# A change to a kernel

A Trainium2 kernel in raw Bass. Each change is traced through the code before it is run; then its result is given, and at the end why.

## The inputs

From the reference program:

~~~python
kernel_name = 'mk_adaln_ffn_d1_seqx_r4_1af548'
~~~

The reference program's inputs, by name, type and shape:

~~~text
x: float32 [64, 64, 256]
cond_1024: float32 [64, 256]
L0_cond_gate_w: float32 [768, 4]
L0_cond_gate_b: float32 [4]
L0_cond_time_w: float32 [256, 8]
L0_cond_time_b: float32 [8]
L0_cond_ew1: float32 [4, 256, 1024]
L0_cond_eb1: float32 [4, 1024]
L0_cond_ew2: float32 [4, 1024, 256]
L0_cond_eb2: float32 [4, 256]
L0_cond_sw1: float32 [256, 1024]
L0_cond_sb1: float32 [1024]
L0_cond_sw2: float32 [1024, 256]
L0_cond_sb2: float32 [256]
L0_ffn_index_b: int32 [512]
L0_ffn_index_t: int32 [512]
L0_ffn_sw1: float32 [128, 256]
L0_ffn_sb1: float32 [128]
L0_ffn_sw2: float32 [128, 256]
L0_ffn_sb2: float32 [128]
L0_ffn_sw3: float32 [256, 128]
L0_ffn_sb3: float32 [256]
L0_ffn_s_ln_g: float32 [128]
L0_ffn_s_ln_b: float32 [128]
L0_ffn_sg_w: float32 [1, 256]
L0_ffn_sg_b: float32 [1]
L0_ffn_eg_w: float32 [8, 256]
L0_ffn_eg_b: float32 [8]
L0_ffn_exp_bias: float32 [8]
L0_ffn_ew1: float32 [8, 128, 256]
L0_ffn_eb1: float32 [8, 128]
L0_ffn_ew2: float32 [8, 128, 256]
L0_ffn_eb2: float32 [8, 128]
L0_ffn_ew3: float32 [8, 256, 128]
L0_ffn_eb3: float32 [8, 256]
L0_ffn_sel_ln_g: float32 [128]
L0_ffn_sel_ln_b: float32 [128]
~~~

## The kernel

This version passes the check below. Parts that the changes do not touch are left out, as marked.

~~~python
from contextlib import ExitStack, contextmanager
import concourse.bass as bass
from concourse import mybir
F32 = mybir.dt.float32
F16 = mybir.dt.float16
I32 = mybir.dt.int32
ACT = mybir.ActivationFunctionType
ALU = mybir.AluOpType
AX = mybir.AxisListType
P = 128
NB, NT, D = 64, 64, 256
TOK = NB * NT
H = 1024
E, SH = 4, 4
DB, HB = D // P, H // P
HEAD = NT // 3
HP = HEAD + (NT - 2 * HEAD)
WS = 1024.0
# ... lines 19 to 31 left out
NSLOT = -(-(NR * SLOTS + sum(LEAD)) // 4) * 4
# ... lines 33 to 36 left out
XC = TOK + SEG + 2
WE = 8192
FE, FH, M = 8, 128, 512
MG = M // P
EPS = 1e-5
ROUND = 12582912.0
NJ = FE + 1
# ... lines 44 to 49 left out
FC = 512
NQ = TOK // FC
NH = 2 * NQ
# ... lines 53 to 56 left out
def program(nc, a):
    with ExitStack() as ctx:
        def sb(name, shape, dt=F32):
            return ctx.enter_context(nc.sbuf_tensor(name, shape, dt))
        def sem(name):
            return ctx.enter_context(nc.semaphore(name))
        W = sb("W", [P, (E + 1) * WE], F16)
        X = sb("X", [P, 2 * DB, XC], F16)
        acc = sb("acc", [P, DB, COLS])
        hbuf = sb("hbuf", [P, 2, 2, HB, CH], F16)
        h32 = sb("h32", [P, 4, 2 * CH])
        xs = sb("xs", [P, 2, 2 * DB, CH], F16)
        ytmp = sb("ytmp", [P, 2, DB, CH])
        ident = sb("ident", [P, P])
        onesm = sb("onesm", [P, P])
        tri = sb("tri", [P, P])
        stage = sb("stage", [P, 2, 1024])
        F0 = sb("F0", [P, 1024], F16)
        V0 = sb("V0", [P, 2, D], F16)
        w3e = sb("w3e", [P, FE, D])
# ... lines 77 to 79 left out
        vals = sb("vals", [P, MG, 4], F16)
# ... lines 81 to 86 left out
        fb1 = sb("fb1", [P, NJ])
        fb2 = sb("fb2", [P, NJ])
        gam = sb("gam", [P, 2])
# ... lines 90 to 98 left out
        xtok = X[:, :, 1:1 + TOK].rearrange("p k (b t) -> p k b t", t=NT)
# ... lines 100 to 110 left out
        oh16 = prep[:, MX:MX + MG * MX // 2].bitcast(F16).rearrange("p (g s) -> p g s", g=MG)
# ... lines 112 to 122 left out
        w30, vg, ce8w = f0w[:, 0:D], f0w[:, D:2 * D], f0w[0:FE, D:2 * D]
        late = [acc[:, 1, q * CB * BS:(q + 1) * CB * BS] for q in range(12, 15)]
        b3e, betrep, mean0, b3s = late[0][0:FE, 0:D], late[1][:, 0:P], late[1][:, P:2 * P], late[2][:, 0:D]
# ... lines 126 to 129 left out
        betm = xsw[:, 4 * NSLOT:4 * NSLOT + 2 * FE * FE].bitcast(F32).rearrange("p (e f) -> p e f", f=FE)
        yw = ytmp[:, :, :, :].rearrange("p a b c -> p (a b c)")
        lhs = yw[:, 0:260].bitcast(F16).rearrange("p (u k c) -> p u k c", u=2, k=2)
# ... lines 133 to 136 left out
        ps1 = [ctx.enter_context(nc.psum_tensor(f"ps_hidden{j}", [P, 512], F32)) for j in range(4)]
        psy2 = ctx.enter_context(nc.psum_tensor("ps_out", [P, 2, 512], F32))
        psy = [psy2[:, j, :] for j in range(2)]
        psg = ctx.enter_context(nc.psum_tensor("ps_small", [P, 512], F32))
        pst = ctx.enter_context(nc.psum_tensor("ps_turn", [P, 512], F32))
        zeros = hbuf[:, 0, 0, 0:2, :].rearrange("p h c -> p (h c)")
        def w1(e, part, db, hb):
            return W[:, bass.ds(e * WE + (part * 2048 + db * 1024 + hb * P), P)]
        def w2(e, part, hb, db):
            return W[:, bass.ds(e * WE + (4096 + part * 2048 + hb * D + db * P), P)]
        def fw(part, which, db):
            at = (part * 2 + which) * 2 * P + db * P
# ... lines 149 to 246 left out
        SW = W32[:, 0:E * WE // 2]
        def take(base, lo, shape, dt=F32):
            n = 1
            for s in shape:
                n *= s
            words = n if dt is not F16 else n // 2
            v = base[:, lo:lo + words]
            if dt is not F32:
                v = v.bitcast(dt)
            names = "abc"[:len(shape)]
            if len(shape) == 1:
                return v
            return v.rearrange(f"p ({' '.join(names)}) -> p {' '.join(names)}",
                               **{c: s for c, s in zip(names, shape)})
        GC = NJ * P
        CR, GR = 3, 6
        chl = take(SW, 0, [CR, 2 * DB, FC], F16)
        ghl = take(SW, 3072, [GR, 2, FC], F16)
        s32 = take(SW, 6144, [2, FC])
        g32 = take(SW, 7168, [2, FC])
        sq = take(SW, 8192, [2, FC])
# ... lines 268 to 273 stand in the diff
        gcg32 = take(hw, 2 * GC, [GC])
        sqg = h32[:, :, :].rearrange("p a b -> p (a b)")[:, 0:GC]
        xw = X[:, :, :].bitcast(F32)
        moe, moe2, xg = yw[:, 0:D], yw[:, D:2 * D], yw[:, 2 * D:3 * D]
        ce8 = yw[0:FE, 3 * D:4 * D]
        stf = stage[:, :, :].rearrange("p a b -> p (a b)")
        ctab = stf[0:1, 0:MX].bitcast(I32)
        rwr = take(stf, 640, [DB, 9])
        rb = stf[:, 668:677]
        eb = stf[:, 680:688]
        io8 = stf[:, 690:698]
        fb2s = stf[:, 700:701]
        rlg = stf[:, 712:721]
        rsg = stf[:, 724:733]
        rsel = stf[:, 736:744]
        rcand = stf[:, 748:756]
        roh = stf[:, 760:768]
        rm = stf[:, 772:782]
        rse = stf[:, 790:798]
        rstdg = stf[:, 800:800 + NJ]
        tmg = stf[:, 812:812 + NJ]
        rstd = stf[:, 836:836 + NQ * MG]
        tms = stf[:, 868:868 + 2 * MG]
        qms = stf[:, 876:876 + 2 * MG]
        sums2 = stf[:, 884:884 + NQ * MG]
# ... lines 299 to 304 stand in the diff
        misc_in, w3s_in, ce8_in, xg_in = sem("misc_in"), sem("w3s_in"), sem("ce8_in"), sem("xg_in")
        x_rows_in = [sem(f"x_rows_in{q}") for q in range(NQ)]
        const2_ready = sem("const2_ready")
        c_hi, c_lo = sem("c_hi"), sem("c_lo")
        s_ready, g_made, g_hi, g_ready = sem("s_ready"), sem("g_made"), sem("g_hi"), sem("g_ready")
        c_done, sq_ready = sem("c_done"), sem("sq_ready")
# ... lines 311 to 316 stand in the diff
        score_ready, diff_ready, mix_ready = sem("score_ready"), sem("diff_ready"), sem("mix_ready")
        hot2_ready, hot_turned, hot_taken, pick_mm = (sem("hot2_ready"), sem("hot_turned"), sem("hot_taken"),
                                                      sem("pick_mm"))
# ... lines 320 to 326 stand in the diff
        def product(which, j):
            n = (j + 1) // 2
            c = (j - SETS[n][0] + which * 2) * P
            return ps1[2 + n % 2][:, c:c + P]
        def centre_bank(n):
            return (ps1[3][:, :], ps1[2][:, :], psy[0][:, 0:P])[n]
        def last_bank(j):
            bank = (ps1[3][:, :], ps1[2][:, :], psy[0], pst[:, :], psg[:, :])[j // 2]
            return bank[:, j % 2 * D:(j % 2 + 1) * D]
        def row_bank(k, n):
            pair = (ps1[0], ps1[1]) if k in (5, 7) else (pst, psg)
            return pair[n // 2][:, n % 2 * D:(n % 2 + 1) * D]
        def fwg(j, which, db):
# ... lines 340 to 343 left out
        def halves(k, part):
            return chl[:, k % CR, part * DB:(part + 1) * DB, :].rearrange("p d (b t) -> p d b t", t=NT)
# ... lines 346 to 354 left out
        def stage2_loads(sp):
            def rows_in(j):
                s = (NPIECE + j) % 2
                if j < 2:
                    sp.wait_ge(r_split, NPIECE - 1 + j)
                else:
                    sp.wait_ge(xc_out[s], 16 * (j // 2))
                sp.dma_start(stage[:, s, :].rearrange("p (n d) -> p n d", d=D),
                             a["xR"][j * FC:(j + 1) * FC, :].rearrange("(n p) d -> p n d", p=P)) \
                    .then_inc(xc_in[s], 16)
            def rows_out(j):
                s = (NPIECE + j) % 2
                sp.wait_ge(xc_made, j + 1)
                sp.dma_start(a["xc"][j], stage[:, s, :]).then_inc(xc_out[s], 16)
            rows_in(0)
            for j in range(1, NQ):
                rows_in(j)
                rows_out(j - 1)
            rows_out(NQ - 1)
            for s in range(2):
                sp.wait_ge(xc_out[s], 16 * (NQ // 2))
            sp.wait_ge(key_ready, 1)
            sp.dma_start(a["keys"].rearrange("(g p) -> p g", p=P), f4[:, 8, :],
                         allow_slow_non_contiguous=True).then_inc(key_out, 16)
            sp.wait_ge(key_out, 16)
            sp.dma_start(keyrow, a["keys"].partition_broadcast(P)).then_inc(key_in, 16)
            sp.wait_ge(rows_ready, 1)
            sp.dma_start(a["gcols"].rearrange("(g p) -> p g", p=P), gcol,
                         allow_slow_non_contiguous=True).then_inc(gcol_out, 16)
            sp.wait_ge(gcol_out, 16)
            sp.dma_start(ctab, a["gcols"].unsqueeze(0)).then_inc(misc_in, 16)
            for dst, src in ((rwr, a["rw"]), (rb, a["rb"].partition_broadcast(P)),
                             (eb, a["eb"].partition_broadcast(P))):
                sp.dma_start(dst, src).then_inc(misc_in, 16)
            sp.wait_ge(ce8_out, 16)
            sp.wait_ge(summed_all, 1)
            for k in range(NQ):
                if k == NQ - 1:
                    sp.wait_ge(late_done, 2)
                sp.dma_start(xw[:, :, k * D:(k + 1) * D],
                             a["xc"][k].rearrange("p (n d) -> p n d", d=D)).then_inc(x_rows_in[k], 16)
                if k == 1:
                    sp.dma_start(fwr, a["fw"]).then_inc(fwr_in, 16)
                    sp.dma_start(w3s, a["w3t"][:, 0:D]).then_inc(w3s_in, 16)
                    sp.dma_start(ce8, a["ce8"]).then_inc(ce8_in, 16)
            out = a["out"].rearrange("(k n p) d -> p k n d", p=P, n=MG)
            for k in range(NQ):
                for h in range(2):
# ... lines 403 to 408 stand in the diff
                if k == NQ - 1:
                    act.wait_ge(late_done, 2)
                if k >= CR:
                    act.wait_ge(ab_done[1], k - CR + 1)
                nc.scalar.activation(halves(k, 0), summed(k), ACT.Copy).then_inc(c_hi, 1)
            def silu(k):
                act.wait_ge(ab_done[0], k + 1)
                if k >= 2:
                    act.wait_ge(g_made, k - 1)
                nc.scalar.activation(s32[:, k % 2, :], ps1[0][:, :], ACT.Silu,
                                     bias=fb1[:, 0:1], scale=1.0 / WS).then_inc(s_ready, 1)
            def square(k):
                act.wait_ge(c_done, k + 1)
                for n in range(MG):
                    i = nc.scalar.activation(sq[:, k % 2, n * P:(n + 1) * P], psy[k % 2][:, n * P:(n + 1) * P],
                                             ACT.Square, accum_out=sums2[:, k * MG + n:k * MG + n + 1])
                i.then_inc(sq_ready, 1)
            def g_high(k):
# ... lines 427 to 429 left out
                nc.scalar.activation(ghl[:, k % GR, 0, :], g32[:, k % 2, :], ACT.Copy,
                                     scale=1.0 / WS).then_inc(g_hi, 1)
            def gsilu(g, n):
                act.wait_ge(gab_done, g * 5 + (n + 1))
                for j in range(SETS[n][0], SETS[n][0] + SETS[n][1]):
                    i = nc.scalar.activation(sg[:, j * P:(j + 1) * P], product(0, j), ACT.Silu,
                                             bias=fb1[:, j:j + 1])
                i.then_inc(gs_ready, 1)
            def score(g):
                act.wait_ge(logit_ready, g + 1)
                nc.scalar.activation(rsg, rlg, ACT.Sigmoid).then_inc(score_ready, 1)
            def mix(g):
                act.wait_ge(diff_ready, g + 1)
# ... lines 443 to 452 stand in the diff
                act.wait_ge(sq_ready, 2 * q + 6)
                two = slice((2 * q + 4) * MG, (2 * q + 6) * MG)
                nc.scalar.activation(roots2[:, two], sums2[:, two], ACT.Sqrt, bias=epss,
                                     scale=WS * WS / FH).then_inc(root_made, 1)
            def groot(g):
                act.wait_ge(gvar_taken, g + 1)
                nc.scalar.activation(tmg, tmg, ACT.Sqrt).then_inc(groot_made, 1)
            act.wait_ge(misc_in, 4 * 16)
            cols = [act.alloc_register(f"act_column{j}") for j in range(16)]
            act.wait_ge(summed_all, 1)
            c_high(0)
            c_high(1)
            for at in range(P - ACOLS, P, 16):
                act.load(cols, ctab[0:1, at:at + 16])
                for j, x in enumerate(cols):
                    col = act.snap(x, min_val=0, max_val=COLS - 1)
                    i = nc.scalar.activation(cgT[:, :, at + j:at + j + 1], column(col), ACT.Copy)
            i.then_inc(cg_act, 1)
            for k in range(NQ):
                silu(k)
                if k + 2 < NQ:
# ... lines 474 to 483 left out
                    gsilu(0, 3)
                if k == 7:
                    mix(0)
                    gsilu(0, 4)
            root(0)
            square(NQ - 1)
            gcentre(0, 0)
            gcentre(0, 1)
            root(1)
            gcentre(0, 2)
            groot(0)
            def group(g):
                for n in range(5):
# ... lines 497 to 502 stand in the diff
            groups_of(act, group)
        def stage2_pe(pe, output_late):
            pe.wait_ge(const2_ready, 1)
            def first(k):
                pe.wait_ge(c_hi, k + 1)
                for which in range(2):
                    if k >= 1:
                        pe.wait_ge((s_ready, g_made)[which], k)
                    n = 0
                    for xp, wp in ((0, 0), (0, 1), (1, 0)):
                        if which == 0 and xp == 1:
                            pe.wait_ge(c_lo, k + 1)
                        for db in range(DB):
                            mm = pe.matmul(ps1[which][:, :], fw(wp, which, db), chl[:, k % CR, 2 * xp + db, :],
                                           start=(n == 0), stop=(n == 5))
                            n += 1
                    mm.then_inc(ab_done[which], 1)
            def centre(k):
# ... lines 521 to 525 left out
                for n in range(MG):
                    for part in range(2):
                        mm = pe.matmul(psy[k % 2][:, n * P:(n + 1) * P], ghl[:, k % GR, part, n * P:(n + 1) * P], Cm,
                                       start=(part == 0), stop=(part == 1))
                mm.then_inc(c_done, 1)
            def second(k):
                if k >= 6:
                    pe.wait_ge(row_done, 2 * (k - 1))
                elif k == 5:
                    pe.wait_ge(g_made, NQ)
                elif k >= 1:
                    pe.wait_ge(row_done, 2 * k)
                for n in range(MG):
                    for i, (gp, vp) in enumerate(((0, 0), (0, 1), (1, 0))):
                        mm = pe.matmul(row_bank(k, n), ghl[:, k % GR, gp, n * P:(n + 1) * P], V0[:, vp, :],
                                       start=(i == 0), stop=(i == 2))
                mm.then_inc(u_done, 1)
            def router(g):
                pe.wait_ge(cg_pool, g + 1)
                pe.wait_ge(cg_act, 1)
                for db in range(DB):
                    pe.matmul(ps1[2][:, P:P + 9], cgT[:, db, :], rwr[:, db, :],
                              start=(db == 0), stop=(db == DB - 1))
            def gfirst(g, s):
                if s >= 2:
                    pe.wait_ge(gg_made, g * 5 + (s - 1))
                for j in range(SETS[s][0], SETS[s][0] + SETS[s][1]):
                    for which in range(2):
                        for db in range(DB):
                            mm = pe.matmul(product(which, j), fwg(j, which, db), cgT[:, db, :],
                                           start=(db == 0), stop=(db == DB - 1))
                mm.then_inc(gab_done, 1)
            def turn_hot(g):
                pe.wait_ge(hot2_ready, g + 1)
                pe.wait_ge(gg_made, g * 5 + 4)
                pe.transpose(ps1[3][0:FE, 0:P], roh, ident[:, :]).then_inc(hot_turned, 1)
            def gcentre(g, n):
                pe.wait_ge(gg_made, g * 5 + (4, 5, 5)[n])
                if n == 0:
                    pe.wait_ge(hot_taken, g + 1)
                if n == 2:
                    pe.wait_ge(sq_ready, NQ)
                j0, m = PARTS[n]
                pe.matmul(centre_bank(n), Cm32, gg[:, j0 * P:(j0 + m) * P], start=True,
# ... lines 570 to 594 stand in the diff
                first(k)
                if k == 6:
                    pe.wait_ge(fwr_in, 16)
                    router(0)
                    gfirst(0, 0)
                    gfirst(0, 1)
                centre(k - 1)
                if k >= 4:
                    second(k - 4)
                if k == 6:
# ... lines 605 to 612 stand in the diff
            for n in range(3):
                gcentre(0, n)
            pe.wait_ge(w3s_in, 16)
            pe.wait_ge(ce8_in, 16)
            pick(0)
            second(6)
            second(7)
            gvariance(0)
            gsecond(0)
            def group(g):
                pe.wait_ge(moe_ready, g)
                router(g)
                for s in range(5):
                    gfirst(g, s)
                turn_hot(g)
# ... lines 628 to 631 left out
                gsecond(g)
            groups_of(pe, group)
        def stage2_dve(dve, link, late_store):
            def c_low(k):
                dve.wait_ge(c_hi, k + 1)
                if k == NQ - 1:
                    dve.wait_ge(late_done, 2)
                nc.vector.tensor_tensor(halves(k, 1), summed(k), halves(k, 0), ALU.subtract).then_inc(c_lo, 1)
            def gated(k):
# ... lines 641 to 644 left out
                nc.vector.scalar_tensor_tensor(g32[:, k % 2, :], ps1[1][:, :], fb2s[:, 0:1], s32[:, k % 2, :],
# ... lines 646 to 654 left out
            def rows(k):
# ... lines 656 to 659 left out
                for n in range(MG):
# ... lines 661 to 663 left out
                    if n % 2 == 1:
                        i.then_inc(row_done, 1)
# ... lines 666 to 670 left out
            def glinks(g):
                def glink(i):
                    count[0] += 1
                    i.then_inc(gstep, 1)
                    dve.wait_ge(gstep, g * total[0] + count[0])
                return glink
            def logits(g):
                dve.wait_ge(gs_ready, g * 5 + 1)
                nc.vector.tensor_tensor(rlg, ps1[2][:, P:P + 9], rb, ALU.add).then_inc(logit_ready, 1)
# ... lines 680 to 685 left out
                                                       sg[:, j * P:(j + 1) * P], ALU.add, ALU.mult)
                i.then_inc(gg_made, 1)
            def choose(g):
                glink = glinks(g)
                dve.wait_ge(score_ready, g + 1)
                glink(nc.vector.tensor_tensor(rsel, rsg[:, 1:9], eb, ALU.add))
                glink(nc.vector.tensor_reduce(rm[:, 0:1], rsel, AX.X, ALU.max))
                glink(nc.vector.scalar_tensor_tensor(rcand, rsel, rm[:, 0:1], io8, ALU.is_equal, ALU.mult))
                glink(nc.vector.tensor_reduce(rm[:, 1:2], rcand, AX.X, ALU.min))
                nc.vector.tensor_scalar(roh, io8, rm[:, 1:2], None, ALU.is_equal).then_inc(hot2_ready, 1)
                dve.wait_ge(hot2_ready, g + 1)
                glink(nc.vector.tensor_tensor(rcand, roh, rsg[:, 1:9], ALU.mult))
                glink(nc.vector.tensor_reduce(rm[:, 5:6], rcand, AX.X, ALU.add))
# ... lines 699 to 705 stand in the diff
                glink(nc.vector.tensor_scalar(rm[:, 3:4], rm[:, 6:7], 0.5, 0.5, ALU.mult, ALU.add))
                glink(nc.vector.tensor_scalar(rm[:, 4:5], rm[:, 6:7], -0.5, 0.5, ALU.mult, ALU.add))
                dve.wait_ge(xg_in, g * 16 + 16)
                glink(nc.vector.scalar_tensor_tensor(moe, c0b, rm[:, 3:4], xg, ALU.mult, ALU.add))
# ... lines 710 to 746 stand in the diff
            c_low(1)
            late_store(0)
            begin()
            for k in range(NQ):
                gated(k)
                if k + 2 < NQ:
                    c_low(k + 2)
                if k == 6:
                    ggated(0, 0)
                g_low(k)
                if k == 0:
                    late_store(1)
                if k == 4:
                    rows(0)
                if k == 5:
                    rows(1)
                if k == 6:
                    ggated(0, 1)
                    rows(2)
# ... lines 766 to 779 stand in the diff
            groots_in(0)
            groots(0)
            mixed(0)
            end()
            def group(g):
                begin()
                for n in range(5):
                    ggated(g, n)
                choose(g)
# ... lines 789 to 794 stand in the diff
            groups_of(dve, group)
        def stage2_pool(pool, link):
            pool.wait_ge(rows_ready, 1)
            link(nc.gpsimd.tensor_scalar(Cm32, ident[:, :], -1.0 / FH, None, ALU.add))
            link(nc.gpsimd.tensor_copy(Cm, Cm32))
            nc.gpsimd.memset(epss, EPS * WS * WS)
            nc.gpsimd.iota(io8, pattern=[[1, FE]], base=-FE, channel_multiplier=0,
                           allow_small_or_imprecise_dtypes=True).then_inc(const2_ready, 1)
            regs = [pool.alloc_register(f"pool_column{j}") for j in range(48)]
            groups = pool.value_load(tab[0:1, NR * ROW + 2:NR * ROW + 3], min_val=1, max_val=MGX)
            def addresses(g, at, j):
                pool.load(regs[j:j + 16], ctab[0:1, g * P + at:g * P + at + 16])
                return [pool.snap(x, min_val=0, max_val=COLS - 1) for x in regs[j:j + 16]]
# ... lines 808 to 820 left out
            def roots(q):
# ... lines 822 to 829 left out
                link(nc.gpsimd.tensor_scalar(tms, sums2[:, two], 1.0 / FH, EPS, ALU.mult, ALU.add))
# ... lines 831 to 837 left out
            def scatter(g):
                pool.wait_ge(moe_ready, g + 1)
                nc.gpsimd.indirect_dma_start(
                    out=a["out"], out_offset=bass.IndirectOffsetOnAxis(ap=sid[:, g:g + 1], axis=0),
                    in_=moe, in_offset=None, bounds_check=TOK - 1, oob_is_err=False).then_inc(scat_done, 16)
# ... lines 843 to 870 left out
        def _(sp):
            for n, (dram, place, *_) in enumerate(opening):
                sp.dma_start(place, dram).then_inc(start_in[n], 16)
                if n == 1:
                    for dst, src in ((b1[:, :], a["b1"]), (b2[:, :], a["b2"])):
                        sp.dma_start(dst, src).then_inc(first_in, 16)
            for q in range(1, 8):
                sp.dma_start(x32[:, :, q * 512:(q + 1) * 512],
                             a["xT"][:, :, q * 512:(q + 1) * 512]).then_inc(x_in[q], 16)
            for dst, src in ((gw, a["gate_w"].rearrange("(k p) e -> p k e", p=P)),
                             (tw, a["time_w"].rearrange("(k p) e -> p k e", p=P)),
                             (gb[:, :], a["gate_b"].partition_broadcast(NB)),
                             (tb[:, :], a["time_b"].partition_broadcast(NB)),
                             (fb1[:, :], a["fb1"]), (fb2[:, :], a["fb2"]), (gam[:, :], a["gam"]), (bet[:, :], a["bet"])):
                sp.dma_start(dst, src).then_inc(small_in, 16)
            sp.dma_start(cond[:, :, :], a["condT"]).then_inc(cond_in, 16)
            sp.dma_start(kint[:, 0, :], a["index_b4"]).then_inc(idx_in, 16)
            sp.dma_start(kint[:, 1, :], a["index_t4"]).then_inc(idx_in, 16)
            for dst, src in ((w30, a["w3t"][:, 0:D]), (b3s, a["b3s"].partition_broadcast(P)), (b3e, a["b3e"]),
                             (w3e[:, :, :], a["w3t"][:, D:NJ * D].rearrange("p (j d) -> p j d", d=D))):
                sp.dma_start(dst, src).then_inc(w3_in, 16)
            for n in range(NPIECE):
                if n >= 2:
                    sp.wait_ge(r_split, n - 1)
# ... lines 895 to 898 left out
                sp.dma_start(dst, src).then_inc(wr_in[n % 2], 16)
            sp.wait_ge(ce_made, 1)
            sp.dma_start(a["ce8"], ce8w).then_inc(ce8_out, 16)
            stage2_loads(sp)
        @block.scalar
        def _(act):
            def open_high(start, end):
                for n in range(start, end):
                    src, hi, lo, scale = opening[n][2:]
                    act.wait_ge(start_in[n], 16)
                    nc.scalar.activation(hi, src, ACT.Copy, scale=scale).then_inc(start_hi, 1)
# ... lines 910 to 912 left out
            def gelus(g, e, size=CH, js=range(4)):
                first = isinstance(g, int) and g == 0
                for j in js:
# ... lines 916 to 918 left out
                    for k in range(2):
                        hb = 2 * j + k
                        i = nc.scalar.activation(
                            h32[:, j, k * size:(k + 1) * size], ps1[j][:, k * size:(k + 1) * size],
                            ACT.Gelu_apprx_tanh, bias=b1[:, bass.ds(e * HB + hb, 1)], scale=1.0 / WS)
                    i.then_inc(h32_ready, 1)
            def store(g, parity):
                act.wait_ge(y_done, g + 1)
                for db in range(DB):
                    i = nc.scalar.activation(
                        atok[:, db, bass.ds(g * CB, CB), :],
                        psy[parity][:, db * CH:(db + 1) * CH].rearrange("p (b t) -> p b t", t=NT),
                        ACT.Identity, bias=b2[:, SH * DB + db:SH * DB + db + 1], scale=1.0 / WS)
                i.then_inc(y_taken, 1)
            def high_piece(e, k):
                act.wait_ge(wr_in[k % 2], e * 32 + 16 * (k // 2 + 1))
                at = k * 1024 + (2048 if k >= 2 else 0)
                nc.scalar.activation(W[:, bass.ds(e * WE + at, 1024)], stage[:, k % 2, :], ACT.Copy,
                                     scale=WS).then_inc(hi_ready, 1)
            def high_f0():
                act.wait_ge(wr_in[0], 16 * (2 * E + 1))
                nc.scalar.activation(F0[:, 0:512], stage[:, 0, 0:512], ACT.Copy, scale=WS).then_inc(hi_ready, 1)
            def high_x(q):
                act.wait_ge(x_in[q], 16)
                src, hi, lo = x_piece(q)
                nc.scalar.activation(hi, src, ACT.Copy).then_inc(x_high, 1)
# ... lines 945 to 954 left out
            nc.scalar.activation(silc[:, :, :], cond[:, :, :], ACT.Exp, scale=-1.0).then_inc(cond_exp, 1)
# ... lines 956 to 979 left out
            for g in range(9, NS1 - 1):
                gelus(g + 1, SH)
                store(g, g % 2)
                if g == 10:
                    act.wait_ge(ce_mm, 1)
                    nc.scalar.activation(V0[:, 0, :], psy[1][:, D:2 * D], ACT.Copy).then_inc(v_hi, 1)
            def expert_of(eng, r):
                return eng.value_load(tab[0:1, bass.ds(r * ROW + SLOTS, 1)], min_val=0, max_val=E - 1)
            def bias(n, e, parity, size):
# ... lines 989 to 991 left out
                for db in range(DB):
                    i = nc.scalar.activation(
                        ytmp[:, bass.ds(parity, 1), db, 0:size].rearrange("p o c -> p (o c)"),
                        psy2[:, bass.ds(parity, 1), db * size:(db + 1) * size].rearrange("p o c -> p (o c)"),
                        ACT.Identity, bias=b2[:, bass.ds(e * DB + db, 1)], scale=1.0 / WS)
# ... lines 997 to 1019 left out
        def _(pe):
            def hidden(g, e, rhs, size=CH):
                first = isinstance(g, int) and g == 0
                for j in range(4):
# ... lines 1024 to 1027 left out
                    for k in range(2):
                        hb = 2 * j + k
                        out = ps1[j][:, k * size:(k + 1) * size]
                        n = 0
                        for wp, xp in ((0, 0), (0, 1), (1, 0)):
                            for db in range(DB):
                                mm = pe.matmul(out, w1(e, wp, db, hb), rhs(xp, db),
                                               start=(n == 0), stop=(n == 5))
                                n += 1
                    mm.then_inc(l1_done, 1)
            def hidden_shared(g):
                if isinstance(g, int) and g % 2 == 0 and g >= 2:
                    pe.wait_ge(x_split, g // 2)
                hidden(g, SH, lambda xp, db: X[:, 2 * xp + db, bass.ds(g * CH + 1, CH)])
# ... lines 1042 to 1046 left out
            def output(g, e, parity, size=CH, between=None):
# ... lines 1048 to 1050 left out
                for db in range(DB):
# ... lines 1052 to 1055 left out
                    for hb in range(HB):
                        for wp, hp in ((0, 0), (0, 1), (1, 0)):
                            h = hbuf[:, bass.ds(parity, 1), hp, hb, 0:size].rearrange("p o c -> p (o c)")
                            mm = pe.matmul(out, w2(e, wp, hb, db), h, start=(n == 0), stop=(n == 3 * HB - 1))
                            n += 1
                mm.then_inc(y_done, 1)
# ... lines 1062 to 1083 left out
            for k in range(DB):
                mm = pe.matmul(psg[0:NB, 8:8 + 2 * E], silc[:, k, :], tw[:, k, :], start=(k == 0), stop=(k == DB - 1))
            mm.then_inc(gate_mm, 1)
# ... lines 1087 to 1090 left out
            pe.matmul(psg[0:NB, 8:8 + E], onesm[0:NB, 0:NB], G[:, 9, :], start=True, stop=True).then_inc(rank_mm, 1)
# ... lines 1092 to 1096 left out
            for u in range(2):
                if u == 1:
# ... lines 1099 to 1101 left out
                    pe.matmul(psy[1][:, D:2 * D], mean0, vg, start=True, stop=True)
                    for f in range(FE):
                        mm = pe.matmul(psy[1][0:FE, 0:D], betm[:, f, :], w3e[:, f, :],
                                       start=(f == 0), stop=(f == FE - 1))
                    mm.then_inc(ce_mm, 1)
                pe.wait_ge(hot_ready, u + 1)
                for part in range(2):
                    pe.matmul(psg[0:1, 0:NSLOT], lhs[:, u, part, 0:1], hot[:, u, :],
                              start=(u == 0 and part == 0), stop=(u == 1 and part == 1))
                for part in range(2):
                    mm = pe.matmul(pst[:, 0:NSLOT], lhs[:, u, part, 1:1 + P], hot[:, u, :],
                                   start=(u == 0 and part == 0), stop=(u == 1 and part == 1))
                mm.then_inc(tab_mm, 1)
# ... lines 1115 to 1134 left out
            def place():
# ... lines 1136 to 1139 left out
                pe.matmul(psg[:, 2 * MG:4 * MG], onesm[:, :], both, start=True, stop=True).then_inc(place_mm, 1)
            def pack():
                pe.wait_ge(place_ready, 1)
                for j in range(MGX):
                    for g in range(MG):
                        mm = pe.matmul(psg[:, 16 + 4 * j:20 + 4 * j], oh16[:, g, j * P:(j + 1) * P], vals[:, g, :],
                                       start=(g == 0), stop=(g == MG - 1))
                mm.then_inc(pack_mm, 1)
# ... lines 1148 to 1186 left out
            def hidden_late(n):
                at = 1 + TOK - (NL - n) * CH
                hidden(late + n, SH, lambda xp, db: X[:, 2 * xp + db, at:at + CH])
# ... lines 1190 to 1198 left out
        def _(dve):
# ... lines 1200 to 1204 left out
            def open_low(start, end):
                for n in range(start, end):
                    src, hi, lo, scale = opening[n][2:]
                    dve.wait_ge(start_hi, n + 1)
                    if scale == 1.0:
                        i = nc.vector.tensor_tensor(lo, src, hi, ALU.subtract)
                    else:
                        i = nc.vector.scalar_tensor_tensor(lo, src, scale, hi, ALU.mult, ALU.subtract)
# ... lines 1213 to 1215 left out
            def splits(g, parity, size=CH, js=range(4)):
                if not (isinstance(g, int) and g < 2):
                    dve.wait_ge(y_done, g - 1)
                for j in js:
                    dve.wait_ge(h32_ready, g * 4 + (j + 1))
                    src = h32[:, j, 0:2 * size].rearrange("p (k t) -> p k t", k=2)
                    hi, lo = (hbuf[:, bass.ds(parity, 1), part, 2 * j:2 * j + 2, 0:size]
                              .rearrange("p o k t -> p (o k) t") for part in range(2))
                    nc.vector.tensor_copy(hi, src).then_inc(h_hi, 1)
                    dve.wait_ge(h_hi, g * 4 + (j + 1))
                    nc.vector.tensor_tensor(lo, src, hi, ALU.subtract).then_inc(h_ready, 1)
# ... lines 1227 to 1236 left out
            def sums(q):
# ... lines 1238 to 1240 left out
                for r, (lo, hi) in enumerate(((0, HEAD), (HEAD, HP), (HP, NT))):
                    i = nc.vector.tensor_reduce(gsum[:, :, r, q * 8:(q + 1) * 8], v[:, :, :, lo:hi],
                                                AX.X, ALU.add)
                i.then_inc(sums_done, 1)
            def low_x(q):
                dve.wait_ge(x_high, q)
                src, hi, lo = x_piece(q)
                nc.vector.tensor_tensor(lo, src, hi, ALU.subtract).then_inc(x_split, 1)
# ... lines 1249 to 1299 left out
            link(nc.vector.tensor_reduce(G[:, 3, 1:2], G[:, 2, :], AX.X, ALU.max))
            nc.vector.tensor_scalar(G[:, 3, 0:1], G[:, 3, 1:2], -1.0, None, ALU.mult).then_inc(gate_log, 1)
            dve.wait_ge(gate_exp, 1)
            link(nc.vector.tensor_reduce(G[:, 3, 2:3], G[:, 4, :], AX.X, ALU.add))
            link(nc.vector.reciprocal(G[:, 3, 3:4], G[:, 3, 2:3]))
            link(nc.vector.tensor_scalar(G[:, 6, :], G[:, 4, :], G[:, 3, 3:4], None, ALU.mult))
            for n, (score, pick) in enumerate(((6, 7), (10, 8))):
                link(nc.vector.tensor_reduce(G[:, 11, n:n + 1], G[:, score, :], AX.X, ALU.max))
                link(nc.vector.scalar_tensor_tensor(G[:, 12, :], G[:, score, :], G[:, 11, n:n + 1], G[:, 20, :],
                                                    ALU.is_equal, ALU.mult))
                link(nc.vector.tensor_reduce(G[:, 13, n:n + 1], G[:, 12, :], AX.X, ALU.min))
# ... lines 1311 to 1332 left out
            link(nc.vector.tensor_reduce(G[:, 18, :], gcnt[:, :, :], AX.X, ALU.add))
# ... lines 1334 to 1372 left out
            link(nc.vector.tensor_reduce(even, evens, AX.X, ALU.add))
# ... lines 1374 to 1380 left out
            nc.vector.tensor_tensor(ce8w, psy[1][0:FE, 0:D], b3e, ALU.add).then_inc(ce_made, 1)
            nc.vector.tensor_tensor(V0[:, 1, :], psy[1][:, D:2 * D], V0[:, 0, :], ALU.subtract).then_inc(v_taken, 1)
# ... lines 1383 to 1402 left out
            def index():
                dve.wait_ge(idx_in, 2 * 16)
                for q in range(2):
                    dve.wait_ge(xc_out[q], 16 * (NQ // 2))
# ... lines 1407 to 1419 left out
            def compare(lo, hi):
                dve.wait_ge(key_in, 16)
                dve.wait_ge(iot_ready, 1)
                for m in range(lo, hi):
                    link(nc.vector.scalar_tensor_tensor(kcmp, keyrow, kb[:, m:m + 1], iot[:, MX - M:MX],
                                                        ALU.is_equal, ALU.mult))
                    link(nc.vector.tensor_reduce(f4[:, 0, m:m + 1], kcmp, AX.X, ALU.min))
# ... lines 1427 to 1459 left out
            def listed():
                dve.wait_ge(pack_mm, 1)
                packed = psg[:, 16:16 + 4 * MGX].rearrange("p (g v u) -> p g v u", v=2, u=2)
                link(nc.vector.tensor_reduce(f5[:, 0, :], packed[:, :, 0, :], AX.X, ALU.add))
                link(nc.vector.tensor_reduce(f5[:, 1, :], packed[:, :, 1, :], AX.X, ALU.add))
# ... lines 1465 to 1476 left out
                link(nc.vector.tensor_reduce(few, f4[0:1, 15, :], AX.X, ALU.add))
# ... lines 1478 to 1516 left out
            def extra_step(r, parity):
# ... lines 1518 to 1520 left out
                if 3 <= r < 3 + NQ:
# ... lines 1522 to 1551 left out
        def _(pool):
# ... lines 1553 to 1561 left out
            nc.gpsimd.tensor_scalar(gams[:, :], gam[:, :], WS, None, ALU.mult).then_inc(gain_ready, 1)
            link(nc.gpsimd.memset(X[:, :, 0:1], 0.0))
            link(nc.gpsimd.memset(X[:, :, 1 + TOK:XC], 0.0))
            link(nc.gpsimd.memset(onesm[:, :], 1.0))
            link(nc.gpsimd.affine_select(out=ident[:, :], in_=onesm[:, :], compare_op=ALU.is_equal, fill=0.0,
                                         base=0, pattern=[[1, P]], channel_multiplier=-1))
            link(nc.gpsimd.affine_select(out=tri[:, :], in_=onesm[:, :], compare_op=ALU.is_gt, fill=0.0,
# ... lines 1569 to 1586 left out
            link(nc.gpsimd.tensor_scalar(mean0, ident[:, :], -1.0 / FH, None, ALU.add))
            link(nc.gpsimd.tensor_scalar(betrep, onesm[:, :], bet[:, 0:1], None, ALU.mult))
            link(nc.gpsimd.memset(betm, 0.0))
            for e in range(FE):
# ... lines 1591 to 1594 left out
            def stage_columns(r, parity):
                if r == 14:
                    for q in range(2):
                        pool.wait_ge(xc_out[q], 16 * (NQ // 2))
# ... lines 1599 to 1603 left out
            def copy_columns(parity, slots):
                cols = [pool.snap(x, min_val=0, max_val=XC - SEG) for x in regs[0:slots]]
                for j in range(slots):
                    i = nc.gpsimd.tensor_copy(xs[:, parity, :, j * SEG:(j + 1) * SEG],
                                              X[:, :, bass.ds(cols[j], SEG)])
# ... lines 1609 to 1627 left out
def kernel(**inputs):
# ... lines 1629 to 1638 left out
    arrays = {
# ... lines 1640 to 1647 left out
        "fw": first.reshape(NJ, 2, FH, DB, P).transpose(4, 0, 1, 3, 2).reshape(P, NJ * 2 * DB * FH),
        "w3t": last.transpose(2, 0, 1).reshape(P, NJ * D),
        "fb1": rows(v["ffn_sb1"], v["ffn_eb1"]), "fb2": rows(v["ffn_sb2"], v["ffn_eb2"]),
        "gam": rows(v["ffn_s_ln_g"], v["ffn_sel_ln_g"]), "bet": rows(v["ffn_s_ln_b"], v["ffn_sel_ln_b"]),
        "b3s": v["ffn_sb3"], "b3e": v["ffn_eb3"],
        "rw": np.concatenate([v["ffn_sg_w"], v["ffn_eg_w"]]).T.reshape(DB, P, 9).transpose(1, 0, 2),
        "rb": np.concatenate([v["ffn_sg_b"], v["ffn_eg_b"]]), "eb": v["ffn_exp_bias"],
    }
    arrays = {n: np.ascontiguousarray(q) for n, q in arrays.items()}
    nc = bacc.Bacc("TRN2", target_bir_lowering=False, num_devices=1)
    a = {n: nc.dram_tensor(f"in_{n}", q.shape, mybir.dt.from_np(q.dtype), kind="ExternalInput").ap()
         for n, q in arrays.items()}
    a["out"] = nc.dram_tensor("out_rows", (TOK, D), F32, kind="ExternalOutput").ap()
# ... lines 1661 to 1666 stand in the diff
    got = np.asarray(r.results[0]["out_rows"]).reshape(NB, NT, D)
    return got[:, np.argsort(order), :]
~~~

## The check

Each version is built for the chip and then run in the instruction-level simulator with its race detector on. The run must end, and the outputs must be finite and agree with the reference within bounds. A version can fail by a data race, a semaphore race, a deadlock, NaN or inf, wrong values, a read of memory that it has not written, or a refusal by the build. The simulator fills memory that was never written with NaN and refuses most reads of bytes that still belong to an earlier tile. The race detector takes semaphore waits and drains, with what follows from them, as order. Queue order serves between TensorE's matmuls and transposes, except in the row-tile case below; on another engine it does not order a compute instruction's write after an earlier compute instruction's read, whatever the distance. It also counts as data races, when nothing orders them, two engines on one PSUM bank and 32-partition quadrant, reads included; two matmuls from different row tiles of one tiling mode into one bank and quadrant; and two Pool instructions in which different Q7 cores both read or both write the same 16 partitions, the cores being counted from each operand's start partition. A wait on an engine's compute instruction covers its earlier compute instructions. Most reads of SBUF or PSUM bytes last written under another tensor's name are refused, padding included.

## Change 1, to the kernel above

~~~diff
--- before.py
+++ after.py
@@ -268,6 +268,7 @@
         cgT = take(SW, 9216, [DB, P])
         w3s = take(SW, 9472, [D])
         fwr = take(SW, 9728, [NJ * 2 * DB * P])
+        mask = take(SW, 14336, [FE * P], F16)
         hw = hbuf[:, :, :, :, :].rearrange("p a b c d -> p (a b c d)").bitcast(F32)
         sg = take(hw, 0, [GC])
         gg = take(hw, GC, [GC])
@@ -299,6 +300,7 @@
         roots2 = stf[:, 916:916 + NQ * MG]
         epss = stf[:, 948:949]
         ohT = stf[0:FE, 1024:1024 + P]
+        ohT16 = take(stf, 1344, [P], F16)[0:FE, :]
         Cm32 = stf[:, 1152:1152 + P]
         Cm = take(stf, 1280, [P], F16)
         ab_done = [sem("a_done"), sem("b_done")]
@@ -311,6 +313,8 @@
         var_taken, gvar_taken = sem("var_taken"), sem("gvar_taken")
         u_done, row_done, out_done, scat_done = sem("u_done"), sem("row_done"), sem("out_done"), sem("scat_done")
         cg_act = sem("cg_act")
+        mask_out, mask_in, gmask_made = sem("mask_out"), sem("mask_in"), sem("gmask_made")
+        pick_taken = sem("pick_taken")
         cg_pool, fwr_in, late_done = sem("cg_pool"), sem("fwr_in"), sem("late_done")
         root_made, groot_made, root_step = sem("root_made"), sem("groot_made"), sem("root_step")
         logit_ready = sem("logit_ready")
@@ -320,7 +324,6 @@
         gab_done, gs_ready, gg_made = sem("gab_done"), sem("gs_ready"), sem("gg_made")
         gcen_done, gsq_ready, gvar_mm = sem("gcen_done"), sem("gsq_ready"), sem("gvar_mm")
         gu_done, moe_ready, gstep = sem("gu_done"), sem("moe_ready"), sem("gstep")
-        moe_step = [sem("moe_step0"), sem("moe_step1")]
         SETS = ((0, 1), (1, 2), (3, 2), (5, 2), (7, 2))
         PARTS = ((0, 4), (4, 4), (8, 1))
         MAGIC = float(0x5f3759df)
@@ -403,6 +406,11 @@
                     sp.wait_ge(row_done, 2 * k + h + 1)
                     sp.dma_start(out[:, k, 2 * h:2 * h + 2, :],
                                  xw[:, 2 * h:2 * h + 2, k * D:(k + 1) * D]).then_inc(out_done, 16)
+                if k == 2:
+                    sp.wait_ge(hot_taken, 1)
+                    sp.dma_start(a["hots"], ohT16).then_inc(mask_out, 16)
+                    sp.wait_ge(mask_out, 16)
+                    sp.dma_start(mask, a["hots"].rearrange("e t -> (e t)").partition_broadcast(P)).then_inc(mask_in, 16)
             sp.wait_ge(out_done, 16 * NH)
         def stage2_act(act):
             def c_high(k):
@@ -443,10 +451,8 @@
                 nc.scalar.activation(rm[:, 6:7], rm[:, 2:3], ACT.Tanh, scale=0.5).then_inc(mix_ready, 1)
             def gcentre(g, n):
                 act.wait_ge(gcen_done, g * 3 + (n + 1))
-                j0, j1 = PARTS[n][0], PARTS[n][0] + PARTS[n][1]
-                for lo, hi, gain in ((0, 1, 0), (1, 4, 1)) if n == 0 else ((j0, j1, 1),):
-                    nc.scalar.activation(gcg32[:, lo * P:hi * P], centre_bank(n)[:, (lo - j0) * P:(hi - j0) * P],
-                                         ACT.Copy, scale=gam[:, gain:gain + 1])
+                if n == 0:
+                    nc.scalar.activation(gcg32[:, 0:P], centre_bank(0)[:, 0:P], ACT.Copy, scale=gam[:, 0:1])
                 cols = slice(PARTS[n][0] * P, (PARTS[n][0] + PARTS[n][1]) * P)
                 nc.scalar.activation(sqg[:, cols], centre_bank(n), ACT.Square).then_inc(gsq_ready, 1)
             def root(q):
@@ -497,6 +503,10 @@
                     gsilu(g, n)
                 score(g)
                 mix(g)
+                act.wait_ge(hot_taken, g + 1)
+                nc.scalar.dma_start(a["hots"], ohT16).then_inc(mask_out, 16)
+                act.wait_ge(mask_out, g * 16 + 16)
+                nc.scalar.dma_start(mask, a["hots"].rearrange("e t -> (e t)").partition_broadcast(P)).then_inc(mask_in, 16)
                 for n in range(3):
                     gcentre(g, n)
                 groot(g)
@@ -570,25 +580,22 @@
                           stop=True).then_inc(gcen_done, 1)
             def gvariance(g):
                 pe.wait_ge(gsq_ready, g * 3 + 3)
+                pe.wait_ge(pick_taken, g + 1)
                 for j in range(NJ):
-                    mm = pe.matmul(psy[0][:, D + j:D + j + 1], sqg[:, j * P:(j + 1) * P], onesm[:, 0:1],
+                    mm = pe.matmul(psy[1][:, j:j + 1], sqg[:, j * P:(j + 1) * P], onesm[:, 0:1],
                                    start=True, stop=True)
                 mm.then_inc(gvar_mm, 1)
             def pick(g):
                 pe.wait_ge(sq_ready, NQ)
                 pe.matmul(psy[1][:, D:2 * D], ohT, ce8, start=True, stop=True).then_inc(pick_mm, 1)
-            def gsecond(g, lo=0, hi=NJ):
-                if lo == 0:
-                    pe.wait_ge(gsq_ready, g * 3 + 2)
-                for j in range(lo, hi):
-                    if j == 4:
-                        pe.wait_ge(gvar_taken, g + 1)
-                    if j == 6:
-                        pe.wait_ge(row_done, 2 * NQ - 2)
-                    w = w3s if j == 0 else w3e[:, j - 1, :]
-                    mm = pe.matmul(last_bank(j), gcg32[:, j * P:(j + 1) * P], w, start=True, stop=True)
-                    if j % 2 == 1 or j == NJ - 1:
-                        mm.then_inc(gu_done, 1)
+            def gsecond(g):
+                pe.wait_ge(gsq_ready, g * 3 + 2)
+                pe.wait_ge(gmask_made, g * 3 + 3)
+                pe.matmul(last_bank(0), gcg32[:, 0:P], w3s, start=True, stop=True).then_inc(gu_done, 1)
+                for j in range(1, NJ):
+                    mm = pe.matmul(last_bank(2), gcg32[:, j * P:(j + 1) * P], w3e[:, j - 1, :],
+                                   start=(j == 1), stop=(j == NJ - 1))
+                mm.then_inc(gu_done, 1)
             first(0)
             output_late(1)
             for k in range(1, NQ):
@@ -605,8 +612,8 @@
                     gfirst(0, 2)
                     gfirst(0, 3)
                 if k == 7:
+                    turn_hot(0)
                     gfirst(0, 4)
-                    turn_hot(0)
             centre(NQ - 1)
             second(5)
             second(4)
@@ -699,7 +706,16 @@
                 nc.vector.tensor_tensor(rm[:, 2:3], rsg[:, 0:1], rm[:, 5:6], ALU.subtract).then_inc(diff_ready, 1)
             def take_hot(g):
                 dve.wait_ge(hot_turned, g + 1)
+                nc.vector.tensor_copy(ohT16, ps1[3][0:FE, 0:P])
                 nc.vector.tensor_copy(ohT, ps1[3][0:FE, 0:P]).then_inc(hot_taken, 1)
+            def gmask(g, n):
+                dve.wait_ge(gsq_ready, g * 3 + (n + 1))
+                dve.wait_ge(mask_in, g * 16 + 16)
+                lo, hi = max(PARTS[n][0], 1), PARTS[n][0] + PARTS[n][1]
+                nc.vector.scalar_tensor_tensor(gcg32[:, lo * P:hi * P],
+                                               centre_bank(n)[:, (lo - PARTS[n][0]) * P:(hi - PARTS[n][0]) * P],
+                                               gam[:, 1:2], mask[:, (lo - 1) * P:(hi - 1) * P],
+                                               ALU.mult, ALU.mult).then_inc(gmask_made, 1)
             def weights(g):
                 glink = glinks(g)
                 dve.wait_ge(mix_ready, g + 1)
@@ -710,37 +726,27 @@
                 glink(nc.vector.tensor_scalar(rse, roh, rm[:, 4:5], None, ALU.mult))
             def groots_in(g):
                 dve.wait_ge(gvar_mm, g + 1)
-                nc.vector.tensor_scalar(tmg, psy[0][:, D:D + NJ], 1.0 / FH, EPS, ALU.mult,
+                nc.vector.tensor_scalar(tmg, psy[1][:, 0:NJ], 1.0 / FH, EPS, ALU.mult,
                                         ALU.add).then_inc(gvar_taken, 1)
             def groots(g):
                 glink = glinks(g)
                 dve.wait_ge(groot_made, g + 1)
                 glink(nc.vector.reciprocal(rstdg, tmg))
                 glink(nc.vector.tensor_tensor(rse, rse, rstdg[:, 1:NJ], ALU.mult))
+                glink(nc.vector.tensor_reduce(rm[:, 7:8], rse, AX.X, ALU.add))
                 glink(nc.vector.tensor_tensor(rstdg[:, 0:1], rstdg[:, 0:1], rm[:, 3:4], ALU.mult))
             def picked(g):
                 dve.wait_ge(pick_mm, g + 1)
-                nc.vector.tensor_scalar(moe2, psy[1][:, D:2 * D], rm[:, 4:5], None, ALU.mult).then_inc(moe_step[1], 1)
-            def mixed(g, lo=0, hi=NJ):
-                if lo == 0:
-                    dve.wait_ge(gu_done, g * 5 + 1)
-                    nc.vector.scalar_tensor_tensor(moe, last_bank(0), rstdg[:, 0:1], moe, ALU.mult,
-                                                   ALU.add).then_inc(moe_step[0], 1)
-                for j in range(max(lo, 1), hi):
-                    if j == NJ - 1:
-                        dve.wait_ge(moe_step[1], g * 5 + 5)
-                        nc.vector.tensor_tensor(moe2, moe2, moe, ALU.add).then_inc(moe_step[0], 1)
-                    if j % 2 == 0:
-                        dve.wait_ge(gu_done, g * 5 + (j // 2 + 1))
-                    if j == NJ - 1:
-                        dve.wait_ge(moe_step[0], g * 5 + 5)
-                        nc.vector.scalar_tensor_tensor(moe, last_bank(j), rse[:, j - 1:j], moe2, ALU.mult,
-                                                       ALU.add).then_inc(moe_ready, 1)
-                        continue
-                    dve.wait_ge(moe_step[j % 2], g * 5 + (j + 1) // 2)
-                    part = (moe, moe2)[j % 2]
-                    nc.vector.scalar_tensor_tensor(part, last_bank(j), rse[:, j - 1:j], part, ALU.mult,
-                                                   ALU.add).then_inc(moe_step[j % 2], 1)
+                nc.vector.scalar_tensor_tensor(moe, psy[1][:, D:2 * D], rm[:, 4:5], moe, ALU.mult,
+                                               ALU.add).then_inc(pick_taken, 1)
+            def mixed(g):
+                glink = glinks(g)
+                dve.wait_ge(pick_taken, g + 1)
+                dve.wait_ge(gu_done, g * 2 + 1)
+                glink(nc.vector.scalar_tensor_tensor(moe, last_bank(0), rstdg[:, 0:1], moe, ALU.mult, ALU.add))
+                dve.wait_ge(gu_done, g * 2 + 2)
+                nc.vector.scalar_tensor_tensor(moe, last_bank(2), rm[:, 7:8], moe, ALU.mult,
+                                               ALU.add).then_inc(moe_ready, 1)
             dve.wait_ge(misc_in, 4 * 16)
             link(nc.vector.tensor_scalar(fb2s, fb2[:, 0:1], WS, None, ALU.mult))
             c_low(0)
@@ -766,14 +772,16 @@
                     ggated(0, 2)
                     ggated(0, 3)
                     choose(0)
+            take_hot(0)
             rows(3)
-            take_hot(0)
             ggated(0, 4)
             weights(0)
             late_roots(2)
             rows(4)
             rows(5)
             picked(0)
+            for n in range(3):
+                gmask(0, n)
             late_roots(3)
             rows(6)
             rows(7)
@@ -789,6 +797,8 @@
                 weights(g)
                 take_hot(g)
                 picked(g)
+                for n in range(3):
+                    gmask(g, n)
                 groots_in(g)
                 groots(g)
                 mixed(g)
@@ -1661,6 +1671,7 @@
     a["xc"] = nc.dram_tensor("moved_rows", (NQ, P, MG * D), F32, kind="Internal").ap()
     a["ce8"] = nc.dram_tensor("expert_rows", (FE, D), F32, kind="Internal").ap()
     a["keys"] = nc.dram_tensor("row_keys", (M,), F32, kind="Internal").ap()
+    a["hots"] = nc.dram_tensor("hot_rows", (FE, P), F16, kind="Internal").ap()
     a["gcols"] = nc.dram_tensor("gather_columns", (MX,), I32, kind="Internal").ap()
     program(nc, a)
     r = run(nc, [{f"in_{n}": q for n, q in arrays.items()}], core_ids=[0])
~~~

### Trace

1. The hunks, in order.
- `mask`: new F16 view of `W`, words 14336 to 14847 of `SW`, 1024 elements.
- `ohT16`: new F16 view of `stage`, words 1344 to 1407, partitions 0 to 7.
- New semaphores `mask_out`, `mask_in`, `gmask_made`, `pick_taken`; `moe_step` goes.
- SP: after `k == 2` of the output loop, `ohT16` goes to `hots` and returns broadcast into `mask`.
- ScalarE `gcentre`: only `gcg32[:, 0:P]` is copied; in `group`, the same two DMAs on the ACT queue.
- TensorE: `gvariance` writes `psy[1][:, j]` after `pick_taken`; `gsecond` writes `last_bank(0)` once and accumulates j = 1 to 8 in `last_bank(2)`; `turn_hot(0)` moves before `gfirst(0, 4)`.
- VectorE: `take_hot` gains a copy into `ohT16`; new `gmask`; `groots_in` reads `psy[1]`; `groots` gains a reduce into `rm[:, 7:8]`; `picked` and `mixed` accumulate into `moe`; `take_hot(0)` moves before `rows(3)`; `gmask` is called three times after `picked`.
- New DRAM tensor `hots`, F16 [8, 128].

2. Do the new views overlap live bytes? `fwr` starts at 9728 and has 9·2·2·128 = 4608 words, ending at 14336, where `mask` starts. `SW` has 4·8192/2 = 16384 words, so 14848 fits. `Cm` covers words 1280 to 1343, `ohT16` 1344 to 1407, inside the 2048 words of `stf`. `rm[:, 7:8]` is word 779, inside 772 to 781. No overlap.

3. Operands. Both DMAs are F16 to F16, so no cast is asked of SP or ACT. The broadcast repeats only the source. `gmask` has one PSUM tensor input, a pointer scalar and one SBUF input, all from partition 0. The `ohT16` copy reads PSUM and writes SBUF. All are legal for their engines.

4. Do the two copies in `take_hot` conflict? They write different bytes and both read `ps1[3]` on one engine. `hot_taken` sits on the second and covers the first. `hot_turned` orders both after the transpose.

5. Semaphore counts. `mask_out` and `mask_in` reach 16 from SP for g = 0. For g = 1, ACT waits `mask_out` ≥ 32 and `gmask` waits `mask_in` ≥ 32; for g = 2, 48. The ACT DMA of group 1 follows `hot_taken` ≥ 2, which VectorE raises after `gmask(0, n)` passed `mask_in` ≥ 16, so one DMA per semaphore is in flight. `gu_done` gains 2 per group against waits of 2g+1 and 2g+2; `gmask_made` gains 3 against 3g+3. The rewrite of `mask` in group g follows `hot_taken` ≥ g+1, which covers `gmask(g-1, ·)`.

6. Is there a wait cycle at g = 0? SP at `k == 2` needs `row_done` ≥ 6 (`rows(2)`) and `hot_taken` ≥ 1; both come from VectorE before `gmask`. `take_hot(0)` needs `turn_hot(0)`, which needs `hot2_ready` ≥ 1 (`choose(0)`) and `gg_made` ≥ 4 (`ggated(0, 3)`), both earlier on VectorE. `rows(3)` needs `second(3)`, issued before `turn_hot(0)` at k = 7. `gfirst(0, 4)` waits `gg_made` ≥ 3. `gvariance(0)` waits `pick_taken` ≥ 1, raised before `gmask`. `gsecond(0)` waits `gmask_made` ≥ 3, raised by `gmask`, whose own waits are `gsq_ready` ≥ 3 and `mask_in`. The bodies of `rows` and `late_roots` are left out; the printed waits form no cycle.

7. Does the moved `turn_hot(0)` collide with `gfirst(0, 4)`? `gfirst(0, 4)` writes `product(·, 7)` and `product(·, 8)`: n = 4, bank `ps1[2]`. The transpose and `take_hot` use `ps1[3]`, last read by `ggated(0, 3)` and covered by `gg_made` ≥ 4. Different banks.

8. Do `gmask` reads meet ScalarE's reads of the centre banks? `gmask(g, n)` waits `gsq_ready` ≥ 3g+n+1, raised by the `Square` of that bank, which covers the earlier copy. For n = 0 it reads columns 128 to 511 of `ps1[3]` with `mask[:, 0:384]`; n = 1 reads `ps1[2]` with `mask[:, 384:896]`; n = 2 reads `psy[0][:, 0:128]` with `mask[:, 896:1024]`. Shapes agree. ScalarE's next steps read the other banks, and `root` and `groot` read SBUF.

9. Do TensorE writes meet `gmask`? `second(6)` uses `pst`, `psg`; `second(7)` uses `ps1[0]`, `ps1[1]`. `gvariance` now writes `psy[1]`, away from `psy[0]`, after `pick_taken` covers the read of `psy[1][:, D:2 * D]`. `gsecond` writes `ps1[3]` and `ps1[2]` after `gmask_made` ≥ 3g+3. The removed waits `gvar_taken` and `row_done` ≥ 14 guarded `psy[0]`, `pst` and `psg`, which `gsecond` no longer writes. VectorE reads `ps1[3]` on `gu_done` ≥ 2g+1 while TensorE writes `ps1[2]`, another bank. `groots_in` reads `psy[1]` after `gvar_mm`; `pick(g+1)` follows `moe_ready` ≥ g+1, which covers that read.

10. The accumulation group in `last_bank(2)` = `ps1[2][:, 0:256]`: `start` at j = 1, `stop` at j = 8, no other matmul between them in that bank. The Trainium skill, page "PSUM — Partial Sum Buffer", states that the first matmul clears the written bits of its own bank only, so the j = 0 matmul in `ps1[3]` leaves this group alone.

11. The `moe` chain on VectorE. `weights` writes `moe` under `glink`; `picked` reads and rewrites it; `mixed` waits `pick_taken` ≥ g+1, then has a `glink` between its two steps. `rm[:, 7:8]` is written under `glink` after `rse`. The `glink` count per group rises by two; `begin` and `end` are left out, and every wait is formed from `count[0]` and `total[0]`.

12. `ohT16` across trips. The SP read finishes before `mask_out` ≥ 16, then `mask_in` ≥ 16, which VectorE waits for before `take_hot(1)`. Its first write into `stage[:, 1, ·]` follows `misc_in` ≥ 64, whose DMAs SP issues after both `xc_out` waits. `mask` lands in expert 3's weight words, and SP issues that DMA after `summed_all` and `late_done` ≥ 2; what raises those is left out. The first read of `mask` follows its DMA under the name `W`.

13. Values. `mask[p, e·128 + t] = roh[t, e]`, exact in F16. `gcg32` block j has features on partitions and tokens on columns, so block j = e+1 is zeroed for unchosen tokens. The sum over j leaves the chosen expert's product per token. `rse` is one-hot times weight times `rstdg`, so its sum in `rm[:, 7:8]` is the chosen factor. The old result `moe + shared + rm4·pick + Σ rse_j·bank_j` is reproduced. `sqg` still comes from the unmasked banks.

14. Weighing. No fault is found on the printed lines. The riskiest new access is `gmask` reading `ps1[3]`, `ps1[2]` and `psy[0]` between ScalarE's reads and TensorE's writes; `dve.wait_ge(gsq_ready, g * 3 + (n + 1))` and `pe.wait_ge(gmask_made, g * 3 + 3)` close it. The remaining exposure lies in omitted orderings around `mask` and the group loop, where a data race would be the likeliest failure. The forecast is a pass.

Verdict before the run: it passes the check (chance of passing: 66 in 100).

### Result

The version passed the check. It also gave the right result on a Trainium2 chip.

## Why change 1 passed

A near version failed with a data race:

~~~text
PsumBankConflict: PSUM bank conflict (core 0): DVE READ(ps_hidden3) and the earlier Activation READ(ps_hidden3) both use PSUM bank 3, partitions 0-31, and nothing orders them: the earlier instruction is Activation instruction #613 and engine DVE is only synchronized with Activation instructions through #611.
Prior Instruction I-4589 : ACT Activation out=[dt.float32@h32_set:[[2048, 128], [1, 512]]] in=[dt.float32@ps_hidden3_set:[[512, 128], [1, 512]], 0, 1, 0] func=ActivationFunctionType.Square  update:S[gsq_ready]++1
[cut]
~~~

From that version to this one (the hunks that bear on the fault; 4 others are left out):

~~~diff
--- before.py
+++ after.py
@@ -708,5 +710,5 @@
                 nc.vector.tensor_copy(ohT, ps1[3][0:FE, 0:P]).then_inc(hot_taken, 1)
             def gmask(g, n):
-                dve.wait_ge(gcen_done, g * 3 + (n + 1))
+                dve.wait_ge(gsq_ready, g * 3 + (n + 1))
                 dve.wait_ge(mask_in, g * 16 + 16)
                 lo, hi = max(PARTS[n][0], 1), PARTS[n][0] + PARTS[n][1]
~~~

The place most open to failure is `gmask`, a new VectorE reader of the centre banks. TensorE fills them and ScalarE reads them for its `ACT.Square`.

The rule comes from the check's text and from the Trainium skill, page "PSUM — Partial Sum Buffer": two engines on one bank and 32-partition quadrant must be ordered, reads against reads included. The page reports wrong data for colliding readers on trn2.

The near version began `gmask` with `dve.wait_ge(gcen_done, g * 3 + (n + 1))`. ScalarE's `gcentre` waits on the same semaphore value, so one matmul released both readers and nothing ordered them. For n = 0, `centre_bank(0)` is `ps1[3]`, the `ps_hidden3` of the message. The earlier access I-4589 is the `Square` over 512 columns that updates `gsq_ready`. The message is cut before the VectorE instruction. On the printed lines only `gmask` at n = 0 fits: `ggated` and `take_hot` precede that matmul through `gg_made` and `hot_taken`, and `mixed` follows the `Square` through `gsq_ready` and `gu_done`.

This version waits `dve.wait_ge(gsq_ready, g * 3 + (n + 1))`. That semaphore is raised by the `Square` itself, the last ScalarE read of that bank in `gcentre`. It also covers the earlier `ACT.Copy` and, through ScalarE's own wait on `gcen_done`, the matmul. Afterwards `pe.wait_ge(gmask_made, g * 3 + 3)` holds `gsecond`'s writes into `ps1[3]` and `ps1[2]` until the three `gmask` reads have finished.

The trace in hindsight. Step 8 decided it, by closing the read against read on the centre banks with the `gsq_ready` wait; step 9 closed the following TensorE writes.

Steps 6, 11 and 12 rested on left-out lines: `rows` and `late_roots`, `begin` and `end`, and the raisers of `summed_all` and `late_done`. Step 11 also took `glink` as ordering `moe` between `weights` and `picked`. The pass settles these doubts for the groups that the test input runs: no cycle, consistent `gstep` counts, and no race on the `mask` bytes in `W`.

To carry over. When a change adds a second engine as reader of a PSUM bank and quadrant, check that it waits, directly or through another engine's wait, for the first reader's completion. A wait on the producing matmul alone releases both readers together.
